# A change to a kernel

A Trainium2 kernel in Tile for eight cores. Each change is traced through the code before it is run; then its result is given, and at the end why.

## The inputs

From the reference program:

~~~python
kernel_name = 'mk_seq_preln_d1_jaxref_r8_476f52'
_drawn_inputs = setup_float32
def setup_float32(seed: int=0):
    np.random.seed(seed)
    _w = jnp.asarray
    def _L0_attn_setup():
        import jax, jax.numpy as jnp
        import numpy as np
        D_MODEL = 256
        GN_EPS = 1e-05
        key = jax.random.key(0)
        ks = jax.random.split(key, 6)
        B, T, D = (4, 256, D_MODEL)
        s = 1.0 / np.sqrt(D)
        return {'x': jax.random.normal(ks[0], (B, T, D), dtype=jnp.float32), 'Wr': jax.random.normal(ks[1], (D, D), dtype=jnp.float32) * s, 'Wk': jax.random.normal(ks[2], (D, D), dtype=jnp.float32) * s, 'Wv': jax.random.normal(ks[3], (D, D), dtype=jnp.float32) * s, 'Wo': jax.random.normal(ks[4], (D, D), dtype=jnp.float32) * s, 'decay': jnp.ones((D,), dtype=jnp.float32) * 0.99, 'gn_weight': jnp.ones((D,), dtype=jnp.float32), 'gn_bias': jnp.zeros((D,), dtype=jnp.float32)}
    _L0_attn_in = _L0_attn_setup()
    def _L0_ffn_setup():
        import jax, jax.numpy as jnp
        import numpy as np
        B, S, D, H = (8, 512, 256, 640)
        def ternarize_weight(w):
            abs_mean = jnp.maximum(jnp.mean(jnp.abs(w)), 1e-05)
            thr = 0.7 * abs_mean
            one = jnp.ones((), dtype=w.dtype)
            q = jnp.where(w > thr, one, jnp.where(w < -thr, -one, jnp.zeros((), dtype=w.dtype)))
            return w + jax.lax.stop_gradient(q * abs_mean - w)
        key = jax.random.key(0)
        k1, k2, k3 = jax.random.split(key, 3)
        x = jax.random.normal(k1, (B, S, D), dtype=jnp.float32)
        w_fc = jax.random.normal(k2, (H, D), dtype=jnp.float32) / np.sqrt(D).astype(np.float32)
        w_proj = jax.random.normal(k3, (D, H), dtype=jnp.float32) / np.sqrt(H).astype(np.float32)
        return {'x': x, 'w_fc': w_fc, 'w_proj': w_proj}
    _L0_ffn_in = _L0_ffn_setup()
    _d = {'L0_attn_x': _L0_attn_in['x'], 'L0_attn_Wr': _L0_attn_in['Wr'], 'L0_attn_Wk': _L0_attn_in['Wk'], 'L0_attn_Wv': _L0_attn_in['Wv'], 'L0_attn_Wo': _L0_attn_in['Wo'], 'L0_attn_decay': _L0_attn_in['decay'], 'L0_attn_gn_weight': _L0_attn_in['gn_weight'], 'L0_attn_gn_bias': _L0_attn_in['gn_bias'], 'L0_ffn_w_fc': _L0_ffn_in['w_fc'], 'L0_ffn_w_proj': _L0_ffn_in['w_proj']}
    _x0 = _d['L0_attn_x']
    _d['L0_attn_x'] = jax.random.normal(jax.random.fold_in(jax.random.key(0), 1), (8, 256, 256), dtype=_x0.dtype)
    del _x0
    return _d
def setup_float32(seed=0):
    import zlib
    import numpy as np
    out = dict(_drawn_inputs(seed))
    spreads = {'L0_attn_decay': (0.9900000095367432, 0.2),
     'L0_attn_gn_weight': (1.0, 0.2),
     'L0_attn_gn_bias': (0.0, 0.1)}
    factors = {}
    for name, (base, spread) in spreads.items():
        noise = np.random.default_rng([zlib.crc32(name.encode()), seed]).standard_normal(out[name].shape)
        drawn = base * np.exp(spread * noise) if base else spread * noise
        out[name] = jnp.asarray(drawn.astype(out[name].dtype))
    for name, factor in factors.items():
        out[name] = (out[name] * factor).astype(out[name].dtype)
    return out
def setup_inputs():
    return {k: jnp.asarray(v).astype(jnp.bfloat16) for k, v in setup_float32(0).items()}
~~~

## The kernel

This version passes the check below. Lines that stand in the diff are not repeated here, as marked.

~~~python
from concourse import mybir
from concourse.libnrt import PhysicalAddress, logical_to_physical_core_id
from concourse.masks import make_identity
from concourse.replica_groups import get_dma_mask_from_physical
BF = mybir.dt.bfloat16
F32 = mybir.dt.float32
U16 = mybir.dt.uint16
ACT = mybir.ActivationFunctionType
ALU = mybir.AluOpType
AX = mybir.AxisListType
LN1E10 = 23.025850929940457
LN1E7 = 16.118095550958317
def input_shard_spec():
    ranks = ("core_a", "core_b", "hbm")
    return {
        "L0_attn_x": (ranks, None, None),
        "L0_ffn_w_fc": (ranks, None),
        "L0_ffn_w_proj": (ranks, None),
    }
def route(arm, src_rank):
    root = arm.logical - arm.logical % 8
    src = logical_to_physical_core_id(root + src_rank, arm.node_id_4, trn_type="TRN2")
    dst = logical_to_physical_core_id(root, arm.node_id_4, trn_type="TRN2")
    pa = PhysicalAddress.from_phys(dst, node_id=arm.node_id_4)
    return pa, get_dma_mask_from_physical(src, dst)
def kernel(tc, ins, outs):
    nc = tc.nc
# ... lines 28 to 49 stand in the diff
        everF = S([128, 2, 8, 80], BF, "everF")
        mineP = S([128, 5, 32], BF, "mineP")
# ... lines 52 to 75 stand in the diff
            posb = S([128, 128], BF, "posb")
# ... lines 77 to 94 stand in the diff
            mv1 = S([128, 2, 2], F32, "mv1")
            lv1 = S([128, 2], F32, "lv1")
            rs1 = S([128, 2], F32, "rs1")
            xn = S([128, 2, 256], BF, "xn")
            du = S([128, 2], F32, "du")
# ... lines 100 to 228 stand in the diff
                    for m in range(2):
# ... lines 230 to 395 stand in the diff
~~~

## The check

Each version is built for the chip and then run in the instruction-level simulator with its race detector on. The run must end, and the outputs must be finite and agree with the reference within bounds. A version can fail by a data race, a semaphore race, a deadlock, NaN or inf, wrong values, a read of memory that it has not written, or a refusal by the build. The simulator fills memory that was never written with NaN and refuses most reads of bytes that still belong to an earlier tile. Tile gives a tile its slot at its first write; tiles of one tag take their slots in the order in which the code first writes them, while other ready work may be reordered; a deadlock over slots is found when the kernel is built.

## Change 1, to the kernel above

~~~diff
--- before.py
+++ after.py
@@ -28,22 +28,14 @@
     pid = nc.partition_id()
     out = outs[0]
     V, A, P, T = nc.vector, nc.scalar, nc.gpsimd, nc.tensor
-    with (
-        tc.sbuf_pool(name="sb", bufs=1) as sb,
-        tc.psum_pool(name="ptr", bufs=3) as ptr,
-        tc.psum_pool(name="pmm", bufs=4) as pmm,
-        tc.psum_pool(name="psm", bufs=1) as psm,
-    ):
+    with tc.sbuf_pool(name="sb", bufs=1) as sb, tc.psum_pool(name="ps", bufs=1) as ps:
         def S(shape, dt, name):
             return sb.tile(shape, dt, name=name)
-        def tp(shape, name, dt=BF):
-            return ptr.tile(shape, dt, name=name, tag="tp")
-        def mm(shape, name):
-            return pmm.tile(shape, F32, name=name, tag="mm")
-        def small(shape, name):
-            return psm.tile(shape, F32, name=name, tag="small")
+        def bank(tag, shape, name, dt=F32):
+            return ps.tile(shape, dt, name=name, tag=tag)
         res = [S([128, 256], BF, f"res{n}") for n in range(2)]
-        every = [S([128, 7, 256], BF, f"every{n}") for n in range(2)]
+        groups = ((1, 4), (4, 8))
+        every = [[S([128, b - a, 256], BF, f"every{n}{a}") for a, b in groups] for n in range(2)]
         mineA = S([128, 2], F32, "mineA")
         everA = S([128, 8, 2], F32, "everA")
         mineF = S([128, 2, 80], BF, "mineF")
@@ -52,24 +44,28 @@
         everP = S([128, 8, 5, 32], BF, "everP")
         with (
             tc.manual_schedule(),
-            tc.collective(replica_groups=[list(range(8))], shared_outs=[everA[:], everF[:], everP[:], every[0][:], every[1][:]], sems=5) as cc,
+            tc.collective(
+                replica_groups=[list(range(8))],
+                shared_outs=[everA[:], everF[:], everP[:]] + [e[:] for n in range(2) for e in every[n]],
+                sems=7,
+            ) as cc,
         ):
             def load(name, src, shape, pat, **kw):
                 t = S(shape, BF, name)
                 nc.sync.dma_start(out=t[:], in_=src.rearrange(pat, **kw) if pat else src)
                 return t
             x = load("x", ins["L0_attn_x"][0], [128, 2, 256], "(n p) d -> p n d", p=128)
+            wr = load("wr", ins["L0_attn_Wr"], [128, 2, 256], "(n p) d -> p n d", p=128)
             wk = load("wk", ins["L0_attn_Wk"], [128, 2, 256], "(n p) d -> p n d", p=128)
             wv = load("wv", ins["L0_attn_Wv"], [128, 2, 256], "(n p) d -> p n d", p=128)
-            dcol = load("dcol", ins["L0_attn_decay"], [128, 2], "(n p) -> p n", p=128)
             fc = load("fc", ins["L0_ffn_w_fc"][:, :], [80, 256], None)
             pj = load("pj", ins["L0_ffn_w_proj"][:, :], [32, 640], None)
-            wr = load("wr", ins["L0_attn_Wr"], [128, 2, 256], "(n p) d -> p n d", p=128)
+            dcol = load("dcol", ins["L0_attn_decay"], [128, 2], "(n p) -> p n", p=128)
             wo = load("wo", ins["L0_attn_Wo"], [128, 2, 256], "(n p) d -> p n d", p=128)
             gwc = load("gwc", ins["L0_attn_gn_weight"], [128, 2], "(n p) -> p n", p=128)
             gbc = load("gbc", ins["L0_attn_gn_bias"], [128, 2], "(n p) -> p n", p=128)
             A.preload_act_table_set("natural_log_exp_and_others")
-            wide = S([128, 512], BF, "wide")
+            wide = S([128, 256], BF, "wide")
             V.memset(wide[:], 0.0)
             negb = S([128, 128], BF, "negb")
             V.memset(negb[:], -1.0 / 65536.0)
@@ -77,18 +73,17 @@
             V.memset(posb[:], 1.0 / 65536.0)
             onesw = S([128, 128], F32, "onesw")
             V.memset(onesw[:], 1.0 / 163840.0)
+            onesg = S([128, 128], F32, "onesg")
+            V.memset(onesg[:], 1.0 / 65536.0)
             onec = S([128, 3], BF, "onec")
             for i, c in enumerate((1.0 / 256.0, 1.0, -1.0 / 256.0)):
                 V.memset(onec[:, i : i + 1], c)
-            stat = S([128, 2], BF, "stat")
             ident = S([128, 128], BF, "ident")
             make_identity(nc, ident[:])
-            nident = S([80, 80], BF, "nident")
-            V.tensor_scalar(out=nident[:], in0=ident[0:80, 0:80], scalar1=-1.0, scalar2=None, op0=ALU.mult)
             iota = S([128, 256], F32, "iota")
             P.iota(iota[:], pattern=[[-1, 256]], base=0, channel_multiplier=0, allow_small_or_imprecise_dtypes=True)
-            pwarm = mm([128, 512], "pwarm")
-            def warm(k, n=128):
+            def warm(k, tag, n=128):
+                pwarm = bank(tag, [128, 256], "pwarm")
                 for _ in range(k):
                     T.matmul(pwarm[:, 0:n], lhsT=ident[:], rhs=wide[:, 0:n], start=True, stop=True)
             st1 = S([128, 2, 6], F32, "st1")
@@ -100,129 +95,143 @@
             de = S([128, 2], F32, "de")
             dlg = S([128, 2], F32, "dlg")
             dd = S([128, 2], F32, "dd")
-            gg = S([128, 2, 256], F32, "gg")
+            gg = [S([128, 256], F32, f"gg{m}") for m in range(2)]
             nm1 = S([128, 2], F32, "nm1")
-            for n in range(2):
-                V.bn_stats(out=st1[:, n, :], in_=x[:, n, :])
-            for n in range(2):
-                V.bn_aggr(out=mv1[:, n, :], in_=st1[:, n, :])
-            def lnv(n):
-                A.activation(out=lv1[:, n : n + 1], in_=mv1[:, n, 1:2], func=ACT.Ln, bias=1e-5)
-            def expv(n):
-                A.activation(out=rs1[:, n : n + 1], in_=lv1[:, n : n + 1], func=ACT.Exp, scale=-0.5)
-            def norm(n):
-                V.tensor_scalar(out=xn[:, n, :], in0=x[:, n, :], scalar1=mv1[:, n, 0:1], scalar2=rs1[:, n : n + 1], op0=ALU.subtract, op1=ALU.mult)
+            xnT = S([128, 2, 2, 128], BF, "xnT")
+            wkT = S([128, 2, 2, 128], BF, "wkT")
+            wvT = S([128, 2, 2, 128], BF, "wvT")
+            wrT = S([128, 2, 2, 128], BF, "wrT")
+            def flat(t):
+                return t[:].rearrange("p a b c -> p (a b) c")
             def transposes(p, blocks):
                 for j, b in enumerate(blocks):
                     T.transpose(p[:, j, :], b, ident[:])
             def wblocks(w):
                 return [w[:, m, dk * 128 : dk * 128 + 128] for m in range(2) for dk in range(2)]
-            def flat(t):
-                return t[:].rearrange("p a b c -> p (a b) c")
-            xnT = S([128, 2, 2, 128], BF, "xnT")
-            wkT = S([128, 2, 2, 128], BF, "wkT")
-            wvT = S([128, 2, 2, 128], BF, "wvT")
-            wrT = S([128, 2, 2, 128], BF, "wrT")
-            warm(11)
-            pwk = tp([128, 4, 128], "pwk")
+            def norm(n):
+                V.tensor_scalar(out=xn[:, n, :], in0=x[:, n, :], scalar1=mv1[:, n, 0:1], scalar2=rs1[:, n : n + 1], op0=ALU.subtract, op1=ALU.mult)
+            for n in range(2):
+                V.bn_stats(out=st1[:, n, :], in_=x[:, n, :])
+            for n in range(2):
+                V.bn_aggr(out=mv1[:, n, :], in_=st1[:, n, :])
+            warm(11, "B3")
+            pwr = bank("B2", [128, 4, 128], "pwr", BF)
+            transposes(pwr, wblocks(wr))
+            V.tensor_copy(out=flat(wrT), in_=pwr[:])
+            pwk = bank("B3", [128, 4, 128], "pwk", BF)
             transposes(pwk, wblocks(wk))
-            pwv = tp([128, 4, 128], "pwv")
+            pwv = bank("B4", [128, 4, 128], "pwv", BF)
             transposes(pwv, wblocks(wv))
-            warm(4)
-            lnv(0)
-            lnv(1)
-            expv(0)
-            expv(1)
-            A.activation(out=du[:], in_=dcol[:], func=ACT.Relu, bias=LN1E7)
-            A.copy(out=flat(wkT), in_=pwk[:])
-            A.activation(out=de[:], in_=du[:], func=ACT.Exp, scale=-1.0, bias=LN1E7)
-            A.copy(out=flat(wvT), in_=pwv[:])
-            A.activation(out=dlg[:], in_=de[:], func=ACT.Ln, bias=1.0)
+            for n in range(2):
+                A.activation(out=lv1[:, n : n + 1], in_=mv1[:, n, 1:2], func=ACT.Ln, bias=1e-5)
+            for n in range(2):
+                A.activation(out=rs1[:, n : n + 1], in_=lv1[:, n : n + 1], func=ACT.Exp, scale=-0.5)
+            P.tensor_scalar(out=nm1[:], in0=mv1[:, :, 0], scalar1=-1.0, scalar2=1.0, op0=ALU.mult, op1=ALU.mult)
             norm(0)
             norm(1)
-            pxn0 = tp([128, 2, 128], "pxn0")
-            transposes(pxn0, [xn[:, 0, dk * 128 : dk * 128 + 128] for dk in range(2)])
-            pxn1 = tp([128, 2, 128], "pxn1")
-            transposes(pxn1, [xn[:, 1, dk * 128 : dk * 128 + 128] for dk in range(2)])
-            fab = S([80, 256], BF, "fab")
-            pab = S([32, 640], BF, "pab")
-            V.tensor_scalar(out=fab[:].bitcast(U16), in0=fc[:].bitcast(U16), scalar1=0x7FFF, scalar2=None, op0=ALU.bitwise_and)
-            V.tensor_scalar(out=pab[:].bitcast(U16), in0=pj[:].bitcast(U16), scalar1=0x7FFF, scalar2=None, op0=ALU.bitwise_and)
-            V.tensor_copy(out=xnT[:, 0], in_=pxn0[:])
-            V.tensor_copy(out=xnT[:, 1], in_=pxn1[:])
-            xc = S([128, 2, 256], BF, "xc")
-            P.tensor_scalar(out=nm1[:], in0=mv1[:, :, 0], scalar1=-1.0, scalar2=1.0, op0=ALU.mult, op1=ALU.mult)
-            for n in range(2):
-                P.tensor_scalar(out=xc[:, n, :], in0=x[:, n, :], scalar1=1.0, scalar2=nm1[:, n : n + 1], op0=ALU.mult, op1=ALU.add)
-            def project(wT, m, name):
-                p = mm([128, 256], name)
+            A.activation(out=du[:], in_=dcol[:], func=ACT.Relu, bias=LN1E7)
+            A.activation(out=de[:], in_=du[:], func=ACT.Exp, scale=-1.0, bias=LN1E7)
+            A.copy(out=flat(wkT), in_=pwk[:])
+            A.activation(out=dlg[:], in_=de[:], func=ACT.Ln, bias=1.0)
+            pw = bank("B0", [128, 320], "pw", BF)
+            for dk in range(2):
+                T.transpose(pw[:, dk * 80 : dk * 80 + 80], fc[:, dk * 128 : dk * 128 + 128], ident[0:80, 0:80])
+            for h in range(5):
+                T.transpose(pw[:, 160 + h * 32 : 160 + h * 32 + 32], pj[:, h * 128 : h * 128 + 128], ident[0:32, 0:32])
+            V.tensor_copy(out=flat(wvT), in_=pwv[:])
+            pxn = [bank("B5", [128, 2, 128], "pxn0", BF), bank("B6", [128, 2, 128], "pxn1", BF)]
+            for n in range(2):
+                transposes(pxn[n], [xn[:, n, dk * 128 : dk * 128 + 128] for dk in range(2)])
+            V.tensor_copy(out=xnT[:, 0], in_=pxn[0][:])
+            V.tensor_copy(out=xnT[:, 1], in_=pxn[1][:])
+            V.tensor_reduce(out=mineA[:], in_=pw[:].rearrange("p (i c) -> p i c", i=2), axis=AX.X, op=ALU.add, apply_absolute_value=True)
+            cc.remote_dma_broadcast_einops(everA[:], mineA[:], remote_sem=cc.sems[0], repeat="R p f -> S p R f")
+            cc.wait_inc(cc.sems[0], 16, acquire=[everA[:]])
+            for m in range(2):
+                A.activation(out=gg[m][:], in_=iota[:], func=ACT.Exp, scale=dlg[:, m : m + 1], bias=LN1E10)
+            A.activation(out=dd[:], in_=dlg[:], func=ACT.Exp, scale=-1.0)
+            def project(wT, m, tag, name):
+                p = bank(tag, [128, 256], name)
                 for dk in range(2):
                     T.matmul(p[:], lhsT=wT[:, m, dk, :], rhs=xnT[:, :, dk, :], start=(dk == 0), stop=(dk == 1))
                 return p
-            psA = small([128, 2], "psA")
-            for j in range(2):
-                T.matmul(psA[:, 0:1], lhsT=fab[:, j * 128 : j * 128 + 128], rhs=onec[0:80, 1:2], start=(j == 0), stop=(j == 1))
-            for j in range(5):
-                T.matmul(psA[:, 1:2], lhsT=pab[:, j * 128 : j * 128 + 128], rhs=onec[0:32, 1:2], start=(j == 0), stop=(j == 4))
-            A.copy(out=mineA[:], in_=psA[:])
-            A.activation(out=gg[:, 0, :], in_=iota[:], func=ACT.Exp, scale=dlg[:, 0:1], bias=LN1E10)
-            A.activation(out=gg[:, 1, :], in_=iota[:], func=ACT.Exp, scale=dlg[:, 1:2], bias=LN1E10)
-            A.activation(out=dd[:], in_=dlg[:], func=ACT.Exp, scale=-1.0)
-            cc.remote_dma_broadcast_einops(everA[:], mineA[:], remote_sem=cc.sems[0], repeat="R p f -> S p R f")
-            cc.wait_inc(cc.sems[0], 16, acquire=[everA[:]])
-            pwr = tp([128, 4, 128], "pwr")
-            transposes(pwr, wblocks(wr))
-            V.tensor_copy(out=flat(wrT), in_=pwr[:])
-            pk0 = project(wkT, 0, "pk0")
-            pwo = tp([128, 4, 128], "pwo")
-            transposes(pwo, [wo[:, q, m * 128 : m * 128 + 128] for m in range(2) for q in range(2)])
-            pk1 = project(wkT, 1, "pk1")
-            pws = small([128, 2], "pws")
-            for m in range(2):
-                for q in range(2):
-                    T.matmul(pws[:, m : m + 1], lhsT=wo[:, q, m * 128 : m * 128 + 128], rhs=onec[:, 2:3], start=(q == 0), stop=(q == 1))
-            pr0 = project(wrT, 0, "pr0")
-            pv0 = project(wvT, 0, "pv0")
-            pr1 = project(wrT, 1, "pr1")
-            pv1 = project(wvT, 1, "pv1")
-            ptot = small([128, 16], "ptot")
-            T.matmul(ptot[:], lhsT=onesw[:], rhs=everA[:].rearrange("p r i -> p (r i)"), start=True, stop=True)
             woT = S([128, 2, 256], BF, "woT")
-            nwb = S([128, 2], F32, "nwb")
-            nwbb = S([128, 2], BF, "nwbb")
+            woG = S([128, 2, 256], BF, "woG")
             gwf = S([128, 2], F32, "gwf")
             P.tensor_copy(out=gwf[:], in_=gwc[:])
-            nwg = S([128, 2], F32, "nwg")
-            woG = S([128, 2, 256], BF, "woG")
+            xc = S([128, 2, 256], BF, "xc")
+            for n in range(2):
+                P.tensor_scalar(out=xc[:, n, :], in0=x[:, n, :], scalar1=1.0, scalar2=nm1[:, n : n + 1], op0=ALU.mult, op1=ALU.add)
+            pk0 = project(wkT, 0, "B2", "pk0")
+            pr0 = project(wrT, 0, "B5", "pr0")
+            pwo = bank("B7", [128, 4, 128], "pwo", BF)
+            transposes(pwo, [wo[:, q, m * 128 : m * 128 + 128] for m in range(2) for q in range(2)])
+            pk1 = project(wkT, 1, "B3", "pk1")
+            pws = bank("B1", [128, 2], "pws")
+            for m in range(2):
+                for q in range(2):
+                    T.matmul(pws[:, m : m + 1], lhsT=wo[:, q, m * 128 : m * 128 + 128], rhs=onec[:, 2:3], start=(q == 0), stop=(q == 1))
+            pr1 = project(wrT, 1, "B6", "pr1")
+            pv0 = project(wvT, 0, "B4", "pv0")
+            pv1 = project(wvT, 1, "B7", "pv1")
+            ptot = bank("B1", [128, 2], "ptot")
+            for r_ in range(8):
+                T.matmul(ptot[:], lhsT=onesw[:], rhs=everA[:, r_, :], start=(r_ == 0), stop=(r_ == 7))
             kg = [S([128, 256], F32, f"kg{m}") for m in range(2)]
             kvg = [S([128, 256], F32, f"kvg{m}") for m in range(2)]
             ss = [S([128, 256], BF, f"ss{m}") for m in range(2)]
             r = [S([128, 256], BF, f"r{m}") for m in range(2)]
-            o = S([128, 2, 256], BF, "o")
+            o = [S([128, 256], BF, f"o{m}") for m in range(2)]
             def vkg(m, pk):
-                V.scalar_tensor_tensor(out=kg[m][:], in0=gg[:, m, :], scalar=1.0, in1=pk[:], op0=ALU.min, op1=ALU.mult)
+                V.scalar_tensor_tensor(out=kg[m][:], in0=gg[m][:], scalar=1.0, in1=pk[:], op0=ALU.min, op1=ALU.mult)
             def vkvg(m, pv):
                 V.tensor_tensor(out=kvg[m][:], in0=kg[m][:], in1=pv[:], op=ALU.mult)
             def vscan(m):
                 V.tensor_tensor_scan(out=ss[m][:], data0=dd[:, m : m + 1].broadcast_to([128, 256]), data1=kvg[m][:], initial=0.0, op0=ALU.mult, op1=ALU.add)
             def vout(m):
-                V.tensor_tensor(out=o[:, m, :], in0=ss[m][:], in1=r[m][:], op=ALU.mult)
+                V.tensor_tensor(out=o[m][:], in0=ss[m][:], in1=r[m][:], op=ALU.mult)
+            nwb = S([128, 2], F32, "nwb")
             prs = (pr0, pr1)
+            A.activation(out=pr0[:], in_=pr0[:], func=ACT.Relu, bias=40.0)
             A.copy(out=nwb[:], in_=pws[:])
-            A.copy(out=nwbb[:], in_=nwb[:])
-            A.activation(out=pr0[:], in_=pr0[:], func=ACT.Relu, bias=40.0)
             A.copy(out=woT[:].rearrange("p a (b c) -> p (a b) c", b=2), in_=pwo[:])
             A.activation(out=pr1[:], in_=pr1[:], func=ACT.Relu, bias=40.0)
             for p in prs:
                 A.activation(out=p[:], in_=p[:], func=ACT.Exp, scale=-1.0, bias=40.0)
             for p in prs:
                 A.activation(out=p[:], in_=p[:], func=ACT.Ln, bias=1.0)
+            for m in range(2):
+                A.activation(out=r[m][:], in_=prs[m][:], func=ACT.Exp, scale=-1.0)
+            nwbb = S([128, 2], BF, "nwbb")
+            P.tensor_copy(out=nwbb[:], in_=nwb[:])
+            nwg = S([128, 2], F32, "nwg")
             P.tensor_tensor(out=nwg[:], in0=nwb[:], in1=gwf[:], op=ALU.mult)
             for m in range(2):
                 P.tensor_scalar(out=woG[:, m, :], in0=woT[:, m, :], scalar1=gwf[:, m : m + 1], scalar2=nwg[:, m : m + 1], op0=ALU.mult, op1=ALU.add)
             nwgb = S([128, 2], BF, "nwgb")
             P.tensor_copy(out=nwgb[:], in_=nwg[:])
-            pxc = tp([128, 2, 2, 128], "pxc", F32)
+            thr = S([128, 2], F32, "thr")
+            nthr = S([128, 2], F32, "nthr")
+            am1 = S([128, 2], F32, "am1")
+            fpos = S([128, 160], BF, "fpos")
+            ppos = S([128, 160], BF, "ppos")
+            wfT = pw[:, 0:160]
+            wpT = pw[:, 160:320]
+            vkg(0, pk0)
+            vkg(1, pk1)
+            vkvg(0, pv0)
+            vscan(0)
+            vkvg(1, pv1)
+            vscan(1)
+            V.tensor_scalar(out=thr[:], in0=ptot[:], scalar1=1e-5, scalar2=0.7, op0=ALU.max, op1=ALU.mult)
+            vout(0)
+            V.tensor_scalar(out=nthr[:], in0=ptot[:], scalar1=1e-5, scalar2=-0.7, op0=ALU.max, op1=ALU.mult)
+            vout(1)
+            V.tensor_scalar(out=fpos[:], in0=wfT, scalar1=thr[:, 0:1], scalar2=None, op0=ALU.is_gt)
+            V.scalar_tensor_tensor(out=mineF[:].rearrange("p a b -> p (a b)"), in0=wfT, scalar=nthr[:, 0:1], in1=fpos[:], op0=ALU.is_lt, op1=ALU.subtract)
+            cc.remote_dma_broadcast_einops(everF[:], mineF[:], remote_sem=cc.sems[1], repeat="R p a b -> S p a R b")
+            cc.wait_inc(cc.sems[1], 16, acquire=[everF[:]])
+            pxc = bank("B4", [128, 2, 2, 128], "pxc")
             for n in range(2):
                 for q in range(2):
                     T.matmul(pxc[:, n, q, :], lhsT=xc[:, n, q * 128 : q * 128 + 128], rhs=ident[:], start=True, stop=False)
@@ -230,166 +239,150 @@
                         gb = gbc[:, m : m + 1].broadcast_to([128, 128])
                         T.matmul(pxc[:, n, q, :], lhsT=woT[:, m, q * 128 : q * 128 + 128], rhs=gb, start=False, stop=False)
                         T.matmul(pxc[:, n, q, :], lhsT=nwbb[:, m : m + 1].broadcast_to([128, 128]), rhs=gb, start=False, stop=(m == 1))
-            pB = mm([128, 256], "pB")
+            pB = bank("B2", [128, 256], "pB")
             for m in range(2):
                 T.matmul(pB[:], lhsT=negb[:], rhs=woG[:, m, :], start=(m == 0), stop=(m == 1))
             nB = S([128, 256], BF, "nB")
-            for m in range(2):
-                A.activation(out=r[m][:], in_=prs[m][:], func=ACT.Exp, scale=-1.0)
-            xcT = S([128, 2, 2, 128], BF, "xcT")
-            vkg(0, pk0)
-            vkg(1, pk1)
-            vkvg(0, pv0)
-            vscan(0)
-            vkvg(1, pv1)
-            am = S([128, 2], F32, "am")
-            thr = S([128, 2], F32, "thr")
-            V.tensor_reduce(out=am[:], in_=ptot[:].rearrange("p (r i) -> p i r", r=8), axis=AX.X, op=ALU.add)
-            vscan(1)
-            V.tensor_scalar(out=thr[:], in0=am[:], scalar1=1e-5, scalar2=0.7, op0=ALU.max, op1=ALU.mult)
-            fpos = S([80, 256], BF, "fpos")
-            fneg = S([80, 256], BF, "fneg")
-            ppos = S([32, 640], BF, "ppos")
-            pneg = S([32, 640], BF, "pneg")
-            V.tensor_scalar(out=fpos[:], in0=fc[:], scalar1=thr[0:80, 0:1], scalar2=None, op0=ALU.is_gt)
-            V.tensor_scalar(out=fneg[:], in0=fc[:], scalar1=-1.0, scalar2=thr[0:80, 0:1], op0=ALU.mult, op1=ALU.is_gt)
-            warm(6)
-            pqf = tp([128, 2, 80], "pqf", F32)
-            for dk in range(2):
-                T.matmul(pqf[:, dk, :], lhsT=fpos[:, dk * 128 : dk * 128 + 128], rhs=ident[0:80, 0:80], start=True, stop=False)
-                T.matmul(pqf[:, dk, :], lhsT=fneg[:, dk * 128 : dk * 128 + 128], rhs=nident[:], start=False, stop=True)
             A.copy(out=nB[:], in_=pB[:])
-            A.copy(out=mineF[:], in_=pqf[:])
-            cc.remote_dma_broadcast_einops(everF[:], mineF[:], remote_sem=cc.sems[1], repeat="R p a b -> S p a R b")
-            cc.wait_inc(cc.sems[1], 16, acquire=[everF[:]])
-            warm(8)
-            vout(0)
-            vout(1)
-            V.tensor_scalar(out=ppos[:], in0=pj[:], scalar1=thr[0:32, 1:2], scalar2=None, op0=ALU.is_gt)
-            sq = [S([128, 256], BF, f"sq{m}") for m in range(2)]
-            with nc.allow_low_precision(reason="128 rounded parts of one sum"):
-                for m in range(2):
-                    A.activation(out=sq[m][:], in_=o[:, m, :], func=ACT.Square, accum_out=stat[:, m : m + 1])
-            A.copy(out=xcT[:, 0], in_=pxc[:, 0])
-            psum = small([128, 1], "psum")
+            xcT = [S([128, 2, 128], BF, f"xcT{n}") for n in range(2)]
+            for n in range(2):
+                A.copy(out=xcT[n][:], in_=pxc[:, n])
+            pT = bank("B3", [128, 2, 2, 128], "pT")
+            def outproj(m):
+                for n in range(2):
+                    for q in range(2):
+                        T.matmul(pT[:, n, q, :], lhsT=woG[:, m, q * 128 : q * 128 + 128], rhs=o[m][:, n * 128 : n * 128 + 128], start=(m == 0 and n == 0 and q == 0), stop=False)
+            psum = bank("B1", [128, 1], "psum")
+            pG = bank("B5", [128, 128], "pG")
+            def gram(m):
+                for n in range(2):
+                    b = o[m][:, n * 128 : n * 128 + 128]
+                    T.matmul(pG[:], lhsT=b, rhs=b, start=(m == 0 and n == 0), stop=(m == 1 and n == 1))
+            outproj(0)
+            gram(0)
+            gram(1)
             for j in range(4):
-                T.matmul(psum[:], lhsT=o[:, j // 2, (j % 2) * 128 : (j % 2) * 128 + 128], rhs=onec[:, 1:2], start=(j == 0), stop=(j == 3))
+                T.matmul(psum[:], lhsT=o[j // 2][:, (j % 2) * 128 : (j % 2) * 128 + 128], rhs=onec[:, 1:2], start=(j == 0), stop=(j == 3))
+            outproj(1)
             sumb = S([128, 1], BF, "sumb")
             V.tensor_copy(out=sumb[:], in_=psum[:])
-            V.tensor_scalar(out=pneg[:], in0=pj[:], scalar1=-1.0, scalar2=thr[0:32, 1:2], op0=ALU.mult, op1=ALU.is_gt)
-            pT = [mm([128, 2, 128], f"pT{n}") for n in range(2)]
-            for m in range(2):
-                for n in range(2):
-                    for q in range(2):
-                        T.matmul(pT[n][:, q, :], lhsT=woG[:, m, q * 128 : q * 128 + 128], rhs=o[:, m, n * 128 : n * 128 + 128], start=(m == 0 and q == 0), stop=False)
-            pst = small([128, 3], "pst")
-            T.matmul(pst[:, 0:1], lhsT=posb[:], rhs=sumb[:], start=True, stop=True)
-            T.matmul(pst[:, 1:2], lhsT=negb[:], rhs=sumb[:], start=True, stop=True)
-            for n in range(2):
-                for q in range(2):
-                    T.matmul(pT[n][:, q, :], lhsT=nB[:, q * 128 : q * 128 + 128], rhs=sumb[:].broadcast_to([128, 128]), start=False, stop=(q == 1))
-            for m in range(2):
-                T.matmul(pst[:, 2:3], lhsT=posb[:], rhs=stat[:, m : m + 1], start=(m == 0), stop=(m == 1))
-            pqp = tp([128, 5, 32], "pqp", F32)
-            for h in range(5):
-                T.matmul(pqp[:, h, :], lhsT=ppos[:, h * 128 : h * 128 + 128], rhs=ident[0:32, 0:32], start=True, stop=False)
-                T.matmul(pqp[:, h, :], lhsT=pneg[:, h * 128 : h * 128 + 128], rhs=nident[0:32, 0:32], start=False, stop=True)
+            sqd = S([128, 128], BF, "sqd")
+            stat = S([128, 1], F32, "stat")
+            V.scalar_tensor_tensor(out=sqd[:], in0=pG[:], scalar=1.0, in1=ident[:], op0=ALU.mult, op1=ALU.mult, accum_out=stat[:])
+            V.tensor_scalar(out=ppos[:], in0=wpT, scalar1=thr[:, 1:2], scalar2=None, op0=ALU.is_gt)
+            pmu = bank("B1", [128, 2], "pmu")
+            T.matmul(pmu[:, 0:1], lhsT=posb[:], rhs=sumb[:], start=True, stop=True)
+            T.matmul(pmu[:, 1:2], lhsT=negb[:], rhs=sumb[:], start=True, stop=True)
+            for n in range(2):
+                for q in range(2):
+                    T.matmul(pT[:, n, q, :], lhsT=nB[:, q * 128 : q * 128 + 128], rhs=sumb[:].broadcast_to([128, 128]), start=False, stop=(n == 1 and q == 1))
+            pE = bank("B1", [128, 1], "pE")
+            T.matmul(pE[:], lhsT=onesg[:], rhs=stat[:], start=True, stop=True)
             msq = S([128, 1], F32, "msq")
-            V.tensor_scalar(out=msq[:], in0=pst[:, 0:1], scalar1=pst[:, 1:2], scalar2=1e-5, op0=ALU.mult, op1=ALU.add)
+            V.tensor_scalar(out=msq[:], in0=pmu[:, 0:1], scalar1=pmu[:, 1:2], scalar2=1e-5, op0=ALU.mult, op1=ALU.add)
             nmu = S([128, 1], BF, "nmu")
-            V.tensor_copy(out=nmu[:], in_=pst[:, 1:2])
-            ev = S([128, 1], F32, "ev")
-            V.tensor_scalar(out=ev[:], in0=pst[:, 2:3], scalar1=msq[:], scalar2=1e-5, op0=ALU.add, op1=ALU.mult)
-            V.tensor_copy(out=xcT[:, 1], in_=pxc[:, 1])
+            V.tensor_copy(out=nmu[:], in_=pmu[:, 1:2])
+            V.scalar_tensor_tensor(out=mineP[:].rearrange("p a b -> p (a b)"), in0=wpT, scalar=nthr[:, 1:2], in1=ppos[:], op0=ALU.is_lt, op1=ALU.subtract)
+            cc.remote_dma_broadcast_einops(everP[:], mineP[:], remote_sem=cc.sems[2], repeat="R p a b -> S p R a b")
+            cc.wait_inc(cc.sems[2], 16, acquire=[everP[:]])
             lgv = S([128, 1], F32, "lgv")
             std = S([128, 1], F32, "std")
             rstd = S([128, 1], F32, "rstd")
-            A.activation(out=lgv[:], in_=pst[:, 2:3], func=ACT.Ln, bias=msq[:])
+            A.activation(out=lgv[:], in_=pE[:], func=ACT.Ln, bias=msq[:])
             A.activation(out=std[:], in_=lgv[:], func=ACT.Exp, scale=0.5)
             A.activation(out=rstd[:], in_=lgv[:], func=ACT.Exp, scale=-0.5)
-            A.copy(out=mineP[:], in_=pqp[:])
-            cc.remote_dma_broadcast_einops(everP[:], mineP[:], remote_sem=cc.sems[2], repeat="R p a b -> S p R a b")
-            cc.wait_inc(cc.sems[2], 16, acquire=[everP[:]])
-            pM = small([128, 3], "pM")
+            ev = S([128, 1], F32, "ev")
+            V.tensor_scalar(out=ev[:], in0=pE[:], scalar1=msq[:], scalar2=1e-5, op0=ALU.add, op1=ALU.mult)
+            V.tensor_scalar(out=am1[:], in0=ptot[:], scalar1=1e-5, scalar2=None, op0=ALU.max)
+            sc = S([128, 1], F32, "sc")
+            V.tensor_scalar(out=sc[:], in0=am1[:, 0:1], scalar1=am1[:, 0:1], scalar2=am1[:, 1:2], op0=ALU.mult, op1=ALU.mult)
+            pM = bank("B1", [128, 3], "pM")
             for n in range(2):
                 for m in range(2):
-                    T.matmul(pM[:, n : n + 1], lhsT=o[:, m, n * 128 : n * 128 + 128], rhs=nwgb[:, m : m + 1], start=(m == 0), stop=False)
+                    T.matmul(pM[:, n : n + 1], lhsT=o[m][:, n * 128 : n * 128 + 128], rhs=nwgb[:, m : m + 1], start=(m == 0), stop=False)
                     T.matmul(pM[:, n : n + 1], lhsT=nmu[:].broadcast_to([128, 128]), rhs=nwgb[:, m : m + 1], start=False, stop=(m == 1))
             for m in range(2):
                 T.matmul(pM[:, 2:3], lhsT=nwbb[:, m : m + 1].broadcast_to([128, 128]), rhs=gbc[:, m : m + 1], start=(m == 0), stop=(m == 1))
-            warm(8)
-            chunks = ((0, 3), (3, 2))
-            ph = {}
-            fcT = everF[:].rearrange("p a r b -> p a (r b)")
-            y = S([128, 2, 2, 128], BF, "y")
-            ysq = S([128, 2, 2, 128], BF, "ysq")
-            for n in range(2):
-                V.scalar_tensor_tensor(out=y[:, n], in0=xcT[:, n], scalar=std[:], in1=pT[n][:], op0=ALU.mult, op1=ALU.add)
-            for n in range(2):
-                V.tensor_tensor(out=ysq[:, n], in0=y[:, n], in1=y[:, n], op=ALU.mult)
             xm = S([128, 2], F32, "xm")
             V.tensor_scalar(out=xm[:], in0=mv1[:, :, 0], scalar1=pM[:, 2:3], scalar2=None, op0=ALU.subtract)
+            warm(8, "B7")
+            fcT = everF[:].rearrange("p a r b -> p a (r b)")
+            y = [S([128, 2, 128], BF, f"y{n}") for n in range(2)]
+            ysq = [S([128, 2, 128], BF, f"ysq{n}") for n in range(2)]
+            for n in range(2):
+                V.scalar_tensor_tensor(out=y[n][:], in0=xcT[n][:], scalar=std[:], in1=pT[:, n], op0=ALU.mult, op1=ALU.add)
+            for n in range(2):
+                V.tensor_tensor(out=ysq[n][:], in0=y[n][:], in1=y[n][:], op=ALU.mult)
             nrstd = S([128, 1], F32, "nrstd")
             V.tensor_scalar(out=nrstd[:], in0=rstd[:], scalar1=-1.0, scalar2=None, op0=ALU.mult)
             xm1 = S([128, 2], F32, "xm1")
             V.scalar_tensor_tensor(out=xm1[:], in0=pM[:, 0:2], scalar=nrstd[:], in1=xm[:], op0=ALU.mult, op1=ALU.add)
-            am1 = S([128, 2], F32, "am1")
-            V.tensor_scalar(out=am1[:], in0=am[:], scalar1=1e-5, scalar2=None, op0=ALU.max)
-            sc = S([128, 1], F32, "sc")
-            V.tensor_scalar(out=sc[:], in0=am1[:, 0:1], scalar1=am1[:, 0:1], scalar2=am1[:, 1:2], op0=ALU.mult, op1=ALU.mult)
-            rl = [S([128, 5, 128], BF, f"rl{n}") for n in range(2)]
-            hid = [S([128, 5, 128], BF, f"hid{n}") for n in range(2)]
-            def ffn1(n):
-                for h0, nh in chunks:
-                    ph[n, h0] = mm([128, nh, 128], f"ph{n}{h0}")
+            chunks = ((0, 3), (3, 2))
+            tags = (("B2", "B6"), ("B7", "B5"))
+            hid = [[S([128, nh, 128], BF, f"hid{n}{h0}") for h0, nh in chunks] for n in range(2)]
+            rl = [[S([128, nh, 128], BF, f"rl{n}{h0}") for h0, nh in chunks] for n in range(2)]
+            ph = [[], []]
+            for n in range(2):
+                for i, (h0, nh) in enumerate(chunks):
+                    p = bank(tags[n][i], [128, nh, 128], f"ph{n}{h0}")
+                    ph[n].append(p)
                     for h in range(nh):
                         for dk in range(2):
-                            T.matmul(ph[n, h0][:, h, :], lhsT=fcT[:, dk, (h0 + h) * 128 : (h0 + h) * 128 + 128], rhs=y[:, n, dk, :], start=(dk == 0), stop=(dk == 1))
-            def relusq(n):
-                for h0, nh in chunks:
-                    A.activation(out=rl[n][:, h0 : h0 + nh, :], in_=ph[n, h0][:], func=ACT.Relu)
-                    V.tensor_tensor(out=hid[n][:, h0 : h0 + nh, :], in0=rl[n][:, h0 : h0 + nh, :], in1=rl[n][:, h0 : h0 + nh, :], op=ALU.mult)
-            for n in range(2):
-                ffn1(n)
-            relusq(0)
-            for h0, nh in chunks:
-                A.activation(out=rl[1][:, h0 : h0 + nh, :], in_=ph[1, h0][:], func=ACT.Relu)
-            py = []
-            for n in range(2):
-                py.append(tp([128, 2, 128], f"py{n}", F32))
-                for q in range(2):
-                    T.matmul(py[n][:, q, :], lhsT=y[:, n, q, :], rhs=ident[:], start=True, stop=True)
-            pV = small([128, 2], "pV")
-            for n in range(2):
-                for q in range(2):
-                    T.matmul(pV[:, n : n + 1], lhsT=ysq[:, n, q, :], rhs=onec[:, 0:1], start=(q == 0), stop=(q == 1))
+                            T.matmul(p[:, h, :], lhsT=fcT[:, dk, (h0 + h) * 128 : (h0 + h) * 128 + 128], rhs=y[n][:, dk, :], start=(dk == 0), stop=(dk == 1))
+            def relu(n, i):
+                A.activation(out=rl[n][i][:], in_=ph[n][i][:], func=ACT.Relu, scale=-1.0)
+            def square(n, i):
+                V.tensor_tensor(out=hid[n][i][:], in0=rl[n][i][:], in1=rl[n][i][:], op=ALU.mult)
+            def vrelu(n, i):
+                V.tensor_scalar(out=rl[n][i][:], in0=ph[n][i][:], scalar1=0.0, scalar2=None, op0=ALU.min)
+            py = [bank("B0", [128, 2, 128], "py0"), bank("B4", [128, 2, 128], "py1")]
+            for n in range(2):
+                for q in range(2):
+                    T.matmul(py[n][:, q, :], lhsT=y[n][:, q, :], rhs=ident[:], start=True, stop=True)
+            pV = bank("B1", [128, 2], "pV")
+            for n in range(2):
+                for q in range(2):
+                    T.matmul(pV[:, n : n + 1], lhsT=ysq[n][:, q, :], rhs=onec[:, 0:1], start=(q == 0), stop=(q == 1))
+            x1 = [S([128, 256], F32, f"x1{n}") for n in range(2)]
+            def back(n):
+                A.activation(out=x1[n][:], in_=py[n][:].rearrange("p a b -> p (a b)"), func=ACT.Identity, scale=rstd[:], bias=xm1[:, n : n + 1])
             ve2 = S([128, 2], F32, "ve2")
+            iv2 = S([128, 2], F32, "iv2")
+            f2 = S([128, 2], F32, "f2")
+            relu(0, 0)
+            relu(0, 1)
+            relu(1, 0)
+            back(0)
+            back(1)
+            square(0, 0)
+            square(0, 1)
+            vrelu(1, 1)
             V.tensor_scalar(out=ve2[:], in0=pV[:], scalar1=ev[:], scalar2=None, op0=ALU.add)
-            iv2 = S([128, 2], F32, "iv2")
+            square(1, 1)
             V.reciprocal(out=iv2[:], in_=ve2[:])
-            x1 = S([128, 2, 256], F32, "x1")
-            for n in range(2):
-                A.activation(out=x1[:, n, :], in_=py[n][:].rearrange("p a b -> p (a b)"), func=ACT.Identity, scale=rstd[:], bias=xm1[:, n : n + 1])
-            f2 = S([128, 2], F32, "f2")
-            V.tensor_scalar(out=f2[:], in0=iv2[:], scalar1=sc[:], scalar2=None, op0=ALU.mult)
-            for h0, nh in chunks:
-                V.tensor_tensor(out=hid[1][:, h0 : h0 + nh, :], in0=rl[1][:, h0 : h0 + nh, :], in1=rl[1][:, h0 : h0 + nh, :], op=ALU.mult)
-            for n in range(2):
-                pf = mm([128, 256], f"pf{n}")
-                for h in range(5):
-                    T.matmul(pf[:], lhsT=hid[n][:, h, :], rhs=everP[:, :, h, :], start=(h == 0), stop=(h == 4))
-                V.scalar_tensor_tensor(out=res[n][:], in0=pf[:], scalar=f2[:, n : n + 1], in1=x1[:, n, :], op0=ALU.mult, op1=ALU.add)
+            square(1, 0)
+            V.tensor_scalar(out=f2[:], in0=iv2[:], scalar1=sc[:], scalar2=-1.0, op0=ALU.mult, op1=ALU.mult)
+            for n in range(2):
+                pf = bank(("B3", "B2")[n], [128, 256], f"pf{n}")
+                order = [(i, h) for i in ((0, 1), (1, 0))[n] for h in range(chunks[i][1])]
+                for j, (i, h) in enumerate(order):
+                    T.matmul(pf[:], lhsT=hid[n][i][:, h, :], rhs=everP[:, :, chunks[i][0] + h, :], start=(j == 0), stop=(j == 4))
+                V.scalar_tensor_tensor(out=res[n][:], in0=pf[:], scalar=f2[:, n : n + 1], in1=x1[n][:], op0=ALU.mult, op1=ALU.add)
             for arm in tc.SwitchCoreId([mybir.EngineType.Pool]):
                 rank = arm.logical % 8
                 pa, mask = route(arm, rank)
                 if rank:
+                    g = int(rank >= 4)
                     for n in range(2):
-                        cc.remote_dma(every[n][:, rank - 1, :], res[n][:], remote_sem=cc.sems[3 + n], pid=pa.pnc, routing_id=pa.rid, dma_engine_mask=mask)
+                        cc.remote_dma(every[n][g][:, rank - groups[g][0], :], res[n][:], remote_sem=cc.sems[3 + 2 * n + g], pid=pa.pnc, routing_id=pa.rid, dma_engine_mask=mask)
                 else:
-                    cc.wait_entry_barrier(synchronizes=[every[0][:], every[1][:]])
-                    inc = sum(route(arm, r)[1].bit_count() for r in range(1, 8))
+                    cc.wait_entry_barrier(synchronizes=[e[:] for n in range(2) for e in every[n]])
                     for n in range(2):
-                        cc.wait_inc(cc.sems[3 + n], inc, acquire=[every[n][:]])
+                        for g, (a, b) in enumerate(groups):
+                            inc = sum(route(arm, k)[1].bit_count() for k in range(a, b))
+                            cc.wait_inc(cc.sems[3 + 2 * n + g], inc, acquire=[every[n][g][:]])
         for n in range(2):
             nc.sync.dma_start(out=out[0, n * 128 : n * 128 + 128, :], in_=res[n][:], cond=(pid == 0))
-            nc.sync.dma_start(out=out[1:8, n * 128 : n * 128 + 128, :].rearrange("b p d -> p b d"), in_=every[n][:], cond=(pid == 0))
+        for n in range(2):
+            for g, (a, b) in enumerate(groups):
+                nc.sync.dma_start(out=out[a:b, n * 128 : n * 128 + 128, :].rearrange("b p d -> p b d"), in_=every[n][g][:], cond=(pid == 0))
~~~

### Trace

1. The diff, hunk by hunk.
 - Pools: `ptr` (3), `pmm` (4) and `psm` (1) become one PSUM pool `ps`, bufs=1, with tags B0 to B7. `every` splits into groups (1,4) and (4,8), and the collective takes `sems=7`.
 - Loads: `wr` moves up and `dcol` moves down. `wide` shrinks to 256, `onesg` is new, and `stat` and `nident` go.
 - Front: `warm` takes a tag. `pwr`, `pwk`, `pwv` and `pxn` go to B2 to B6. `pw` (B0) holds the transposed FFN weights, and `mineA` is an absolute-value reduction of it.
 - Middle: projections go to B2 to B7. `ptot` is an 8-step accumulation in B1. `thr`, `nthr` and later `am1` read `ptot`. Masks are computed from `pw`.
 - Statistics: `pG` (B5) with `sqd`/`stat`; `psum`, `pmu`, `pE`, `pM` and `pV` share B1; `pT` is one full bank (B3).
 - FFN: hidden tiles split by chunk, with signs flipped. Output: four gather semaphores, 3 to 6.

2. PSUM capacity. Eight tags at one slot each give eight banks of 2 KiB. The largest tiles, `pxc` and `pT`, are 2*2*128*4 = 2048 bytes; `pw` is 320*2 = 640 and `ph` at most 3*128*4 = 1536. Each tag fits one bank, so the pool fills PSUM exactly.

3. Are the transposes into `pw` legal? Starts are dk*160 bytes and 320+h*64 bytes, all multiples of 4, with even runs of 80 or 32. The Trainium skill's PSUM page says each element then lands at its own address. `pw` as "p (i c)" with i=2 gives c=160: the first half is fc (2*80), the second pj (5*32). Both halves are fully written before `mineA` reads them.

4. Does the ternary sign survive? `mineF` = (w < -thr) - (w > thr) = -q, and `mineP` is likewise -q. `ph` is then the negated hidden value. `relu` uses scale=-1.0, giving relu(h); `vrelu` takes min(ph,0), whose square is the same. `pf` carries one minus, and `f2` multiplies by -1.0. The signs cancel.

5. Statistics. `pG` accumulates four products b.T b, so its diagonal holds the sum of o squared over partitions and blocks. `stat` picks that diagonal through `ident`, and `onesg` at 1/65536 averages 128*512 = 65536 values. `psum` with `posb` uses the same divisor. The values agree.

6. `pT` starts only at m=0, n=0, q=0. That clears the whole bank's bits. The other three regions overwrite on first touch and add afterwards; no second start occurs. `pmu` starts twice, but each column takes one matmul, and only bits are cleared, not data. Both are sound.

7. Gather semaphores. Indices are 3+2n+g: n=0 gives 3 and 4, n=1 gives 5 and 6, within `sems=7`. Rank 1 writes `every[n][0][:, 0]`, rank 3 index 2, rank 4 `every[n][1][:, 0]`, rank 7 index 3. Each `inc` sums the mask bit counts of its own range, 1 to 3 or 4 to 7. Every semaphore has one wait by rank 0 for its full count, so partial arrivals cannot meet it.

8. Slot chains outside B1. B2: `pwr`, `pk0`, `pB`, `ph00`, `pf1`; the readers are the `wrT` copy, `vkg(0)`, the `nB` copy and `relu(0,0)`. B3: warm, `pwk`, `pk1`, `pT`, `pf0`. B4: `pwv`, `pv0`, `pxc`, `py1`. B5: `pxn0`, `pr0`, `pG`, `ph13`. B6: `pxn1`, `pr1`, `ph03`. B7: `pwo`, `pv1`, warm, `ph10`. B0: `pw`, `py0`, the last reader of `pw` being `mineP`. Does any reader sit behind work needing the successor? For `pv1`, the `woT` copy frees `pwo` and waits only on earlier matmuls. For `pG`, the last `r[0]` activation frees `pr0` with no need of `pG`. For `py0`, `mineP` precedes `y`. None forms a cycle.

9. B1: `pws`, `ptot`, `psum`, `pmu`, `pE`, `pM`, `pV`. `pws` is freed by the `nwb` copy, which needs only `pr0` and `pws`. Who reads `ptot`? Three Vector instructions: `thr`, `nthr`, and, much later, `V.tensor_scalar(out=am1[:], in0=ptot[:], scalar1=1e-5, ...)`. Before the change `am1` read the SBUF tile `am`; now the PSUM tile must live until this instruction.

10. Can `psum` get its slot meanwhile? Its first write is `T.matmul(psum[:], lhsT=o[j // 2]..., start=(j == 0) ...)`. The tag has one slot, and the slot returns only when all accessors of `ptot` are done, `am1` included. Vector order as written after `vout(1)`: `fpos`, `mineF`, `V.tensor_copy(out=sumb[:], in_=psum[:])`, `sqd`, `ppos`, `msq`, `nmu`, `mineP`, `ev`, then `am1`. So `psum` waits for `am1`, `am1` stands behind `sumb`, and `sumb` waits for `psum`. The cycle is closed.

11. Could the order of the Vector queue open it? `am1` depends on `ptot` alone, so a scheduler free to hoist it would escape. The block is under `tc.manual_schedule()`, which points to the written order on each engine. Even then `pmu` and `pE` stand between: `msq` needs `pmu` and `ev` needs `pE`, both later occupants of B1. Thus three tiles of that tag must come and go before the last read of `ptot`. `bank("B1", ...)` offers no second slot.

12. Remaining places. Reads of `pE` by `lgv` and `ev` precede `pM` without a loop. `xm` and `xm1` read `pM` before `pV` is consumed. The two pointer scalars in `msq` are not both tensor inputs; `in0=pmu` is the only PSUM tensor. `P.tensor_copy(out=nwbb[:], in_=nwb[:])` reads SBUF, so GpSimd stays off PSUM.

13. Weighing. Arithmetic, signs, bank sizes and gather counts hold. The single fault is the late read of `ptot` by `am1` in one-slot tag B1, certain when engine order is as written and found when slots are assigned, before anything runs. The doubt left is whether `am1` may be hoisted. The forecast is a slot deadlock.

Verdict before the run: it deadlocks (chance of passing: 9 in 100).

### Result

The version deadlocked.

~~~text
concourse.bass_interp.DeadlockException: Deadlock detected!
Tile psum_371 (needed by I-381, InstMatmult from kernel.py::265) is waiting for a slot of tag 'B1' of pool 'ps' (bufs=1); all of that tag's slots are held by ptot_283.
If the tiles on a line above must be live at the same time, raise bufs= for their tag or give some of them another tag.
Core 0, ins I-382, InstMatmult from kernel.py::265 deadlocked waiting for instruction I-381, InstMatmult from kernel.py::265 to start in instruction I-382
Core 0, ins I-383, InstMatmult from kernel.py::265 deadlocked waiting for instruction I-382, InstMatmult from kernel.py::265 to start in instruction I-383
Core 0, ins I-385, InstMatmult from kernel.py::254 deadlocked waiting for instruction I-384, InstMatmult from kernel.py::265 to start in instruction I-385
Core 0, ins I-386, InstMatmult from kernel.py::254 deadlocked waiting for instruction I-385, InstMatmult from kernel.py::254 to start in instruction I-386
Core 0, ins I-387, InstMatmult from kernel.py::254 deadlocked waiting for instruction I-386, InstMatmult from kernel.py::254 to start in instruction I-387
Core 0, ins I-388, InstMatmult from kernel.py::254 deadlocked waiting for instruction I-386, InstMatmult from kernels/tile_own_0
~~~

## Trying a fix

Steps 9 to 11 found this: psum_371, needed by I-381, waits for tag B1, held by ptot_283, whose reader am1 stands behind sumb. The last read of ptot must precede the sumb copy; moving am1 beside nthr does that and keeps eight banks.

~~~diff
--- before.py
+++ after.py
@@ -227,4 +227,5 @@
             vout(0)
             V.tensor_scalar(out=nthr[:], in0=ptot[:], scalar1=1e-5, scalar2=-0.7, op0=ALU.max, op1=ALU.mult)
+            V.tensor_scalar(out=am1[:], in0=ptot[:], scalar1=1e-5, scalar2=None, op0=ALU.max)
             vout(1)
             V.tensor_scalar(out=fpos[:], in0=wfT, scalar1=thr[:, 0:1], scalar2=None, op0=ALU.is_gt)
@@ -294,5 +295,4 @@
             ev = S([128, 1], F32, "ev")
             V.tensor_scalar(out=ev[:], in0=pE[:], scalar1=msq[:], scalar2=1e-5, op0=ALU.add, op1=ALU.mult)
-            V.tensor_scalar(out=am1[:], in0=ptot[:], scalar1=1e-5, scalar2=None, op0=ALU.max)
             sc = S([128, 1], F32, "sc")
             V.tensor_scalar(out=sc[:], in0=am1[:, 0:1], scalar1=am1[:, 0:1], scalar2=am1[:, 1:2], op0=ALU.mult, op1=ALU.mult)
~~~

All three readers of ptot now precede sumb on Vector, and am1 needs only ptot, so B1 can pass to psum. The later B1 tiles pmu, pE, pM and pV each have readers that need no successor. The move adds no tile or bank; am1 is already allocated and sc still reads it later. The remaining risk is a second fault hidden by the deadlock, in the new collective slots or in numerical agreement, since nothing had run to the end. Chance of passing: 88 in 100.

The patched version passed the check.

The run confirms that the deadlock is gone and that the outputs agree; it was the simulator's, not a chip's. The patch cures the fault and takes back nothing of the change. It puts `am1` ahead of `vout(1)` on Vector; any place between `nthr` and the `sumb` copy would do. "The last read of ptot must precede the sumb copy" holds only while `psum` stays in B1.

## Why change 1 failed

A tile of a one-slot tag gives the slot back after its last reader, so no instruction ahead of that reader on the same engine may need a later tile of the tag. Under `tc.manual_schedule()` the written order of the Vector queue decides what is ahead. Before the change `V.tensor_reduce(out=am[:], in_=ptot[:]...)` summed the eight ranks' parts into the SBUF tile `am`, and `am1` read `am`, so its late position held no bank.

On a chip. The build stops while the instructions are being ordered, so no program exists and nothing reaches a chip.

The trace in hindsight. The forecast was right, and by the true cause. Steps 9 and 10 decided it. The doubt in step 11, whether `am1` might be hoisted, is settled by the message, in which `ptot` still holds the slot. Its "three tiles of that tag must come and go" is too strong: `psum` and `pmu` must, while `pE` has only to be written for `ev`, and its other reader, `lgv`, may run later.

Step 12 is false where it speaks of "the two pointer scalars in `msq`": only `scalar1=pmu[:, 1:2]` is one, and `scalar2=1e-5` is an immediate.

To carry over. When a change gives a tile of a one-slot tag a later last read, as by reading the PSUM tile itself where an SBUF copy was read, list that tag's later tiles. Check that neither the read's own inputs nor any instruction ahead of it on its engine needs one of them, directly or through another engine.
